# A change to a kernel

A Trainium2 kernel in raw Bass. Each change is traced through the code before it is run; then its result is given, and at the end why.

## The inputs

From the reference program:

~~~python
kernel_name = 'mk_cond_resid_d2_seqx_r8_1b612b'
_drawn_inputs = setup_inputs
def setup_inputs(seed: int=0):
    np.random.seed(seed)
    _w = jnp.asarray
    def _rec_inputs():
        import jax
        import jax.numpy as jnp
        _rk = jax.random.key(seed)
        x = -0.000125 + 0.9999 * jax.random.normal(jax.random.fold_in(_rk, 1), (64, 32, 512), jnp.float32)
        _lenS = 32 - jax.random.randint(jax.random.fold_in(_rk, 7), (64,), 0, max(1, 32 // 4) + 1, jnp.int32)
        _lenS2 = 32 - jax.random.randint(jax.random.fold_in(_rk, 8), (64,), 0, max(1, 32 // 4) + 1, jnp.int32)
        condB_codebook = -0.0625 + 0.715345 * jax.random.normal(jax.random.fold_in(_rk, 11), (64,), jnp.float32)
        itok_B_0_15 = jax.random.randint(jax.random.fold_in(_rk, 12), (64,), 0, 16, jnp.int32)
        return (x, condB_codebook, itok_B_0_15)
    x, condB_codebook, itok_B_0_15 = _rec_inputs()
    def _L0_cond_setup():
        import jax, jax.numpy as jnp
        import numpy as np
        GROUP = 128
        LORA_ALPHA = 32.0
        LORA_RANK = 64
        key = jax.random.key(seed)
        k1, k2, k3, k4 = jax.random.split(key, 4)
        O, I = (512, 512)
        x = jax.random.normal(k1, (4, 256, I), dtype=jnp.float32)
        weight = jax.random.normal(k2, (O, I), dtype=jnp.float32) * 0.02
        wg = weight.reshape(O, I // GROUP, GROUP)
        scale_log = jnp.log(jnp.clip(jnp.max(jnp.abs(wg), axis=2, keepdims=True), 1e-05))
        codebook = jnp.array([-1.0, -0.25, 0.0, 1.0], dtype=jnp.float32)
        lora_A = jax.random.normal(k3, (LORA_RANK, I), dtype=jnp.float32) * 0.02
        lora_B = jax.random.normal(k4, (O, LORA_RANK), dtype=jnp.float32) * 0.02
        return {'x': x, 'weight': weight, 'scale_log': scale_log, 'codebook': codebook, 'lora_A': lora_A, 'lora_B': lora_B}
    _L0_cond_all = _L0_cond_setup()
    _L0_cond_in = {k: v for k, v in _L0_cond_all.items() if k in ('weight', 'scale_log', 'lora_A', 'lora_B')}
    del _L0_cond_all
    def _L1_cond_setup():
        import jax, jax.numpy as jnp
        import numpy as np
        B, C, T = (64, 32, 512)
        S, D = (16, 32)
        key = jax.random.key(seed)
        k1, k2, k3 = jax.random.split(key, 3)
        x = jax.random.normal(k1, (B, C, T), dtype=jnp.float32)
        condition = jax.random.randint(k2, (B,), 0, S, dtype=jnp.int64)
        bound = float(np.sqrt(6.0 / C))
        weights = jax.random.uniform(k3, (S, C, D), dtype=jnp.float32, minval=-bound, maxval=bound)
        return {'x': x, 'condition': condition, 'weights': weights}
    _L1_cond_all = _L1_cond_setup()
    _L1_cond_in = {k: v for k, v in _L1_cond_all.items() if k in ('weights',)}
    del _L1_cond_all
    return {'x': x, 'condB_codebook': condB_codebook, 'itok_B_0_15': itok_B_0_15, 'L0_cond_weight': _L0_cond_in['weight'], 'L0_cond_scale_log': _L0_cond_in['scale_log'], 'L0_cond_lora_A': _L0_cond_in['lora_A'], 'L0_cond_lora_B': _L0_cond_in['lora_B'], 'L1_cond_weights': _L1_cond_in['weights']}
def setup_inputs(seed=0):
    import zlib
    import numpy as np
    out = dict(_drawn_inputs(seed))
    spreads = {}
    factors = {}
    for name, (base, spread) in spreads.items():
        noise = np.random.default_rng([zlib.crc32(name.encode()), seed]).standard_normal(out[name].shape)
        drawn = base * np.exp(spread * noise) if base else spread * noise
        out[name] = jnp.asarray(drawn.astype(out[name].dtype))
    for name, factor in factors.items():
        out[name] = (out[name] * factor).astype(out[name].dtype)
    return out
~~~

## The kernel

This version passes the check below.

~~~python
from contextlib import ExitStack
import concourse.bass as bass
from concourse import mybir
ALU = mybir.AluOpType
ACT = mybir.ActivationFunctionType
F32 = mybir.dt.float32
F32R = mybir.dt.float32r
I32 = mybir.dt.int32
AX_X = mybir.AxisListType.X
P = 128
BIG = 1.5e38
SLOTS = 8
LORA_SCALE = 32.0 / 64.0
LOG2E = 1.4426950408889634
LN2_HI = 0.693359375
LN2_LO = -2.12194440e-4
ROUND = 1.5 * 2.0 ** 23 + 127.0
EXP_COEFFS = [1 / 5040.0, 1 / 720.0, 1 / 120.0, 1 / 24.0, 1 / 6.0, 0.5, 1.0]
def build(nc, x, codebook, tokens, weight, scale_log, lora_a, lora_b, experts, out):
    B, C, T = x.shape
    O, I = weight.shape
    R = lora_a.shape[0]
    L = codebook.shape[0]
    G = scale_log.shape[1]
    NE = experts.shape[0]
    PB = P // C
    RT = B * C // P
    OC = O // P
    IC = I // P
    HALVES = 2
    HO = O // HALVES
    UH = OC // HALVES
    NB_OUT = 3
    STORES = ((4, 4, 4, 4), (4, 4, 4, 2, 1, 1))
    LT = 2
    SHARED_SLOT = SLOTS - 1
    POOL_ADD_AT = (9,11,13)
    POOL_SLOTS = (4, 3)
    PE_UNITS = 1
    KEEP_WARM = (8,0)
    WARM_UP = 10
    Z_FIRST = (15,0,1)
    EARLY = sum(Z_FIRST)
    LATE_HIGH = 11
    TURN_AT = (12,13)
    assert G == IC and T == I and L == 64
    x_rows = x.rearrange("b c t -> (b c) t").rearrange("(r p) t -> p r t", p=P)
    out_rows = out.rearrange("b c t -> (b c) t").rearrange("(r p) t -> p r t", p=P)
    picked_dram = nc.dram_tensor("picked_dram", (B, C * C), F32, kind="Internal").ap()
    with ExitStack() as ctx:
        def sb(name, shape, dt=F32):
            return ctx.enter_context(nc.sbuf_tensor(name, shape, dt))
        def bank(name, shape):
            return ctx.enter_context(nc.psum_tensor(name, shape, F32))
        def sem(name):
            return ctx.enter_context(nc.semaphore(name))
        x_sb = sb("x_sb", [P, RT, T])
        w_sb = sb("w_sb", [P, OC, I])
        la_sb = sb("la_sb", [R, I])
        lb_sb = sb("lb_sb", [P, OC, R])
        slog = sb("slog", [P, OC, G])
        cb_raw = sb("cb_raw", [P, L])
        tok_sb = sb("tok_sb", [B, 1], I32)
        picked = sb("picked", [B, C * C])
        blocks = sb("blocks", [P, RT, P])
        ident = sb("ident", [P, P])
        cb = sb("cb", [P, L])
        half_cb = sb("half_cb", [P, L])
        cbmax = sb("cbmax", [P, 2])
        tree = sb("tree", [P, L + 1])
        used = sb("used", [P, L])
        unused = sb("unused", [P, L])
        level = sb("level", [P, L])
        held = sb("held", [P, L + 1])
        step = sb("step", [P, L])
        step_up = sb("step_up", [P, L])
        key = sb("key", [P, L])
        match = sb("match", [P, SLOTS, L])
        junk = sb("junk", [P, L])
        top = sb("top", [P, SLOTS])
        top_step = sb("top_step", [P, SLOTS])
        base = sb("base", [P, 1])
        count = sb("count", [P, 1])
        count_i = sb("count_i", [P, 1], I32)
        warm_sb = sb("warm_sb", [P, 1])
        NSC = OC * G
        e_x = sb("e_x", [P, NSC])
        e_t = sb("e_t", [P, NSC])
        e_k = sb("e_k", [P, NSC])
        e_r = sb("e_r", [P, NSC])
        e_2k = sb("e_2k", [P, NSC])
        e_p = sb("e_p", [P, 2, NSC])
        scale = sb("scale", [P, OC, G])
        rscale = sb("rscale", [P, OC, G])
        scale_diag = sb("scale_diag", [P, PE_UNITS, G, P])
        lora_sb = sb("lora_sb", [P, I])
        HI = UH * I
        lbt = sb("lbt", [R, O])
        norm = sb("norm", [P, HI])
        jump = sb("jump", [P, SLOTS, HI])
        acc = sb("acc", [P, HI])
        diff = acc
        quant = w_sb
        m_hi = sb("m_hi", [P, IC, O], F32R)
        m_lo = sb("m_lo", [P, IC, O], F32R)
        z_hi = sb("z_hi", [P, RT, IC, P], F32R)
        z_lo = sb("z_lo", [P, RT, IC, P], F32R)
        z_sb = x_sb
        out_sb = x_sb
        delta_ps = bank("delta_ps", [P, UH, I])
        turn_ps = bank("turn_ps", [P, IC, P])
        z_ps = [bank(f"z_ps{i}", [P, IC, P]) for i in range(2)]
        out_ps = bank("out_ps", [P, NB_OUT, 512])
        out_bank = [out_ps[:, k].rearrange("p (i n) -> p i n", i=IC) for k in range(NB_OUT)]
        turn_bank = [turn_ps[:], out_bank[2], turn_ps[:], z_ps[0][:]]
        early_z = [z_ps[0][:], z_ps[1][:], out_bank[0], out_bank[1]]
        def pool_adds(h, s):
            return h * POOL_SLOTS[0] + s - 1
        def z_bank_no(r):
            return r % (4 if r < EARLY else 2)
        lora_in = sem("lora_in")
        slog_in = sem("slog_in")
        cb_in = sem("cb_in")
        tok_in = sem("tok_in")
        w_in = [sem(f"w_in{u}") for u in range(OC)]
        XD = RT // LT
        x_in = [sem(f"x_in{i}") for i in range(XD)]
        picked_in = sem("picked_in")
        gather_started = sem("gather_started")
        blocks_clear = sem("blocks_clear")
        picked_ready = sem("picked_ready")
        pool_step = sem("pool_step")
        ident_ready = sem("ident_ready")
        blocks_ready = sem("blocks_ready")
        lbt_turned = sem("lbt_turned")
        lbt_ready = sem("lbt_ready")
        delta_ready = sem("delta_ready")
        delta_used = sem("delta_used")
        lora_saved = sem("lora_saved")
        picked_out = sem("picked_out")
        scale_ready = sem("scale_ready")
        scale_diag_ready = sem("scale_diag_ready")
        top_matched = sem("top_matched")
        top_step_picked = sem("top_step_picked")
        jump_ready = sem("jump_ready")
        pool_sum_ready = sem("pool_sum_ready")
        quant_ready = sem("quant_ready")
        warm = sem("warm")
        z_copied = sem("z_copied")
        turned = sem("turned")
        m_hi_ready = sem("m_hi_ready")
        m_lo_ready = sem("m_lo_ready")
        z_ready = sem("z_ready")
        z_hi_ready = sem("z_hi_ready")
        z_lo_ready = sem("z_lo_ready")
        out_ready = sem("out_ready")
        out_copied = sem("out_copied")
        stored = sem("stored")
        dve_step = sem("dve_step")
        search_step = sem("search_step")
        block = ctx.enter_context(nc.Block())
        @block.sync
        def _(sp):
            sp.dma_start(tok_sb[:], tokens.rearrange("(b o) -> b o", o=1)).then_inc(tok_in, 16)
            sp.dma_start(slog[:], scale_log.rearrange("(u p) g one -> p u (g one)", p=P)).then_inc(slog_in, 16)
            sp.dma_start(lb_sb[:], lora_b.rearrange("(u p) r -> p u r", p=P)).then_inc(lora_in, 16)
            sp.dma_start(la_sb[:], lora_a).then_inc(lora_in, 16)
            def load_w(u):
                sp.dma_start(w_sb[:, u], weight[u * P:(u + 1) * P]).then_inc(w_in[u], 16)
            def load_x(i):
                rows = slice(i * LT, (i + 1) * LT)
                sp.dma_start(x_sb[:, rows], x_rows[:, rows]).then_inc(x_in[i], 16)
            sp.wait_ge(gather_started, 1)
            load_w(0)
            load_w(1)
            sp.wait_ge(picked_ready, 1)
            sp.dma_start(picked_dram, picked[:]).then_inc(picked_out, 16)
            load_x(0)
            sp.wait_ge(picked_out, 16)
            sp.wait_ge(blocks_clear, 1)
            for q in range(PB):
                sp.dma_start(blocks[q * C:(q + 1) * C, :, q * C:(q + 1) * C],
                             picked_dram.rearrange("(r q) (c d) -> q c r d", q=PB, c=C)[q]
                             ).then_inc(blocks_ready, 16)
            for i in range(1, XD):
                load_x(i)
                if i == XD // 2:
                    load_w(2)
                    load_w(3)
            sent = 0
            for h in range(HALVES):
                r = 0
                for k in STORES[h]:
                    sent += 1
                    sp.wait_ge(out_copied, h * RT + r + k)
                    sp.dma_start(out_rows[:, r:r + k, h * HO:(h + 1) * HO],
                                 out_sb[:, r:r + k, h * HO:(h + 1) * HO]).then_inc(stored, 16)
                    r += k
            sp.wait_ge(stored, 16 * sent)
        @block.gpsimd
        def _(pool):
            nc.gpsimd.memset(ident[:], 0.0).then_inc(pool_step, 1)
            pool.wait_ge(pool_step, 1)
            nc.gpsimd.affine_select(out=ident[:], in_=ident[:], compare_op=ALU.not_equal, fill=1.0, base=0,
                                    pattern=[[-1, P]], channel_multiplier=1).then_inc(ident_ready, 1)
            pool.wait_ge(tok_in, 16)
            nc.gpsimd.indirect_dma_start(picked[:], None, experts.rearrange("e c d -> e (c d)"),
                                         bass.IndirectOffsetOnAxis(ap=tok_sb[:, 0:1], axis=0),
                                         engine_sem=gather_started).then_inc(picked_in, 16)
            nc.gpsimd.memset(blocks[:], 0.0).then_inc(blocks_clear, 1)
            pool.wait_ge(picked_in, 16)
            diagonal = picked[:, 0:C * C:C + 1]
            nc.gpsimd.tensor_scalar(diagonal, diagonal, 1.0, None, ALU.add).then_inc(picked_ready, 1)
            pool.wait_ge(top_matched, 1)
            nc.gpsimd.tensor_tensor(match[:], match[:],
                                    step_up[:].rearrange("p (o l) -> p o l", o=1).broadcast_to([P, SLOTS, L]),
                                    ALU.mult).then_inc(top_step_picked, 1)
            def add_step(h, s):
                pool.wait_ge(jump_ready, h * (POOL_SLOTS[0] + 1) + s + 1)
                if s > 1:
                    pool.wait_ge(pool_sum_ready, pool_adds(h, s))
                place, cols = (s, slice(0, HI)) if s < POOL_SLOTS[h] else (SHARED_SLOT, slice(I, HI))
                nc.gpsimd.tensor_tensor(jump[:, 0, cols], jump[:, 0, cols], jump[:, place, cols], ALU.add
                                        ).then_inc(pool_sum_ready, 1)
            for s in range(1, POOL_SLOTS[0] + 1):
                add_step(0, s)
            for r in range(RT):
                pool.wait_ge(z_copied, r + 1)
                if r >= LATE_HIGH:
                    pool.wait_ge(z_hi_ready, r + 1)
                flat = z_hi[:, r].rearrange("p i n -> p (i n)")
                nc.gpsimd.tensor_tensor(z_lo[:, r].rearrange("p i n -> p (i n)"), z_sb[:, r],
                                        flat.bitcast(F32), ALU.subtract).then_inc(z_lo_ready, 1)
                if r in POOL_ADD_AT:
                    add_step(1, POOL_ADD_AT.index(r) + 1)
        @block.scalar
        def _(act):
            act.dma_start(cb_raw[:], codebook.rearrange("(o l) -> o l", o=1).broadcast_to([P, L])
                          ).then_inc(cb_in, 16)
            act.wait_ge(ident_ready, 1)
            nc.scalar.activation(warm_sb[:], ident[:, 0:1], ACT.Copy).then_inc(warm, 1)
            act.wait_ge(lbt_turned, 1)
            nc.scalar.activation(lbt[:], turn_ps[0:R].rearrange("p a b -> p (a b)"), ACT.Copy,
                                 scale=LORA_SCALE).then_inc(lbt_ready, 1)
            act.wait_ge(scale_ready, 1)
            for u in range(PE_UNITS):
                for g in range(G):
                    nc.scalar.activation(scale_diag[:, u, g], ident[:], ACT.Copy,
                                         scale=scale[:, u, g:g + 1]).then_inc(scale_diag_ready, 1)
            act.wait_ge(delta_ready, UH)
            act.wait_ge(delta_used, 1)
            nc.scalar.activation(lora_sb[:], delta_ps[:, 1], ACT.Copy).then_inc(lora_saved, 1)
            def high_z(r):
                act.wait_ge(z_ready, r + 1)
                bank = early_z[z_bank_no(r)]
                if r < LATE_HIGH:
                    nc.scalar.activation(z_hi[:, r], bank, ACT.Copy).then_inc(z_hi_ready, 1)
                nc.scalar.activation(z_sb[:, r], bank.rearrange("p i n -> p (i n)"), ACT.Copy
                                     ).then_inc(z_copied, 1)
            def late_high(r):
                act.wait_ge(z_copied, r + 1)
                nc.scalar.activation(z_hi[:, r].rearrange("p i n -> p (i n)"), z_sb[:, r], ACT.Copy
                                     ).then_inc(z_hi_ready, 1)
            def high_m(u):
                act.wait_ge(turned, u + 1)
                nc.scalar.activation(m_hi[:, :, u * P:(u + 1) * P], turn_bank[u], ACT.Copy).then_inc(m_hi_ready, 1)
            def copy_out(n):
                h, r = n // RT, n % RT
                act.wait_ge(out_ready, n + 1)
                nc.scalar.activation(out_sb[:, r, h * HO:(h + 1) * HO], out_ps[:, n % NB_OUT, 0:HO],
                                     ACT.Copy).then_inc(out_copied, 1)
            for u in range(UH):
                for r in range(sum(Z_FIRST[:u]), sum(Z_FIRST[:u + 1])):
                    high_z(r)
                high_m(u)
            for r in range(sum(Z_FIRST[:UH]), EARLY):
                high_z(r)
            for r in range(RT):
                if r + EARLY < RT:
                    high_z(r + EARLY)
                copy_out(r)
                if r + LATE_HIGH < RT:
                    late_high(r + LATE_HIGH)
                if r == TURN_AT[0]:
                    high_m(2)
                if r == TURN_AT[1]:
                    high_m(3)
            for n in range(RT, 2 * RT):
                copy_out(n)
        @block.tensor
        def _(pe):
            pe.wait_ge(ident_ready, 1)
            for _ in range(WARM_UP):
                nc.tensor.matmul(delta_ps[:, 0, 0:P], ident[:], ident[:], start=True, stop=True)
            pe.wait_ge(lora_in, 32)
            for u in range(OC):
                last = nc.tensor.transpose(turn_ps[0:R, u, :], lb_sb[:, u, :], ident[:])
            last.then_inc(lbt_turned, 1)
            def delta(u):
                if u == 0:
                    pe.wait_ge(lbt_ready, 1)
                if u == UH:
                    pe.wait_ge(delta_used, 1)
                if u == UH + 1:
                    pe.wait_ge(lora_saved, 1)
                nc.tensor.matmul(delta_ps[:, u % UH], lbt[:, u * P:(u + 1) * P], la_sb[:], start=True,
                                 stop=True).then_inc(delta_ready, 1)
            def make_z(r):
                pe.wait_ge(x_in[r // (RT // XD)], 16)
                if r == 0:
                    pe.wait_ge(blocks_ready, 16 * PB)
                before = [t for t in range(r) if z_bank_no(t) == z_bank_no(r)]
                if before:
                    pe.wait_ge(z_copied, before[-1] + 1)
                for i in range(IC):
                    last = nc.tensor.matmul(early_z[z_bank_no(r)][:, i, :], x_sb[:, r, i * P:(i + 1) * P], blocks[:, r, :],
                                            start=True, stop=True)
                last.then_inc(z_ready, 1)
            def turn(u):
                pe.wait_ge(quant_ready, u + 1)
                if u == 0:
                    pe.wait_ge(scale_diag_ready, PE_UNITS * G)
                if u == 2:
                    pe.wait_ge(m_lo_ready, 1)
                if u == 3:
                    pe.wait_ge(z_copied, RT)
                own = slice(u * P, (u + 1) * P)
                for i in range(IC):
                    chunk = slice(i * P, (i + 1) * P)
                    if u >= PE_UNITS:
                        last = nc.tensor.transpose(turn_bank[u][:, i, :], quant[:, u, chunk], ident[:])
                        continue
                    nc.tensor.matmul(turn_bank[u][:, i, :], quant[:, u, chunk], scale_diag[:, u, i], start=True, stop=False)
                    if i == u:
                        nc.tensor.matmul(turn_bank[u][:, i, :], ident[:], ident[:], start=False, stop=False)
                    last = nc.tensor.matmul(turn_bank[u][:, i, :], la_sb[:, chunk], lbt[:, own], start=False, stop=True)
                last.then_inc(turned, 1)
            def product(n):
                h, r = n // RT, n % RT
                if r == 0:
                    pe.wait_ge(m_hi_ready, (h + 1) * UH)
                    pe.wait_ge(m_lo_ready, (h + 1) * UH)
                if h == 0:
                    pe.wait_ge(z_hi_ready, r + 1)
                    pe.wait_ge(z_lo_ready, r + 1)
                    before = [t for t in range(EARLY) if z_bank_no(t) == 2 + n]
                    if before:
                        pe.wait_ge(z_copied, before[-1] + 1)
                if n >= NB_OUT:
                    pe.wait_ge(out_copied, n - NB_OUT + 1)
                dst = out_ps[:, n % NB_OUT, 0:HO]
                cols = slice(h * HO, (h + 1) * HO)
                k = 0
                for i in range(IC):
                    for zz, mm in ((z_lo, m_hi), (z_hi, m_lo), (z_hi, m_hi)):
                        last = nc.tensor.matmul(dst, zz[:, r, i, :], mm[:, i, cols], start=(k == 0),
                                                stop=(k == 3 * IC - 1))
                        k += 1
                last.then_inc(out_ready, 1)
            delta(0)
            delta(1)
            for _ in range(KEEP_WARM[0]):
                nc.tensor.matmul(out_ps[:, 2, 0:P], ident[:], ident[:], start=True, stop=True)
            delta(2)
            delta(3)
            for _ in range(KEEP_WARM[1]):
                nc.tensor.matmul(out_ps[:, 2, 0:P], ident[:], ident[:], start=True, stop=True)
            make_z(0)
            for r in range(1, Z_FIRST[0]):
                make_z(r)
            turn(0)
            for r in range(Z_FIRST[0], sum(Z_FIRST[:2])):
                make_z(r)
            turn(1)
            for r in range(sum(Z_FIRST[:UH]), EARLY):
                make_z(r)
            for r in range(RT):
                if r + EARLY < RT:
                    make_z(r + EARLY)
                product(r)
                if r == TURN_AT[0]:
                    turn(2)
                if r == TURN_AT[1]:
                    turn(3)
            for n in range(RT, 2 * RT):
                product(n)
        @block.vector
        def _(dve):
            done = [0]
            def run(ins):
                done[0] += 1
                ins.then_inc(dve_step, 1)
                return done[0]
            def need(n):
                dve.wait_ge(dve_step, n)
            V = nc.vector
            dve.wait_ge(slog_in, 16)
            s_in = slog[:].rearrange("p u g -> p (u g)")
            a = run(V.tensor_scalar(e_x[:], s_in, -87.0, 88.0, ALU.max, ALU.min))
            dve.wait_ge(cb_in, 16)
            b = run(V.tensor_reduce(cbmax[:, 0:1], cb_raw[:], AX_X, ALU.max, apply_absolute_value=True))
            need(a)
            a = run(V.tensor_scalar(e_t[:], e_x[:], LOG2E, ROUND, ALU.mult, ALU.add))
            need(b)
            b = run(V.tensor_scalar(cbmax[:, 1:2], cbmax[:, 0:1], 1e-8, None, ALU.max))
            need(a)
            a = run(V.tensor_scalar(e_k[:], e_t[:], ROUND, None, ALU.subtract))
            need(b)
            b = run(V.reciprocal(cbmax[:, 0:1], cbmax[:, 1:2]))
            need(a)
            a = run(V.scalar_tensor_tensor(e_r[:], e_k[:], -LN2_HI, e_x[:], ALU.mult, ALU.add))
            need(b)
            b = run(V.tensor_scalar(cb[:], cb_raw[:], cbmax[:, 0:1], None, ALU.mult))
            need(a)
            a = run(V.scalar_tensor_tensor(e_r[:], e_k[:], -LN2_LO, e_r[:], ALU.mult, ALU.add))
            need(b)
            b = run(V.tensor_scalar(half_cb[:], cb[:], 0.5, None, ALU.mult))
            run(V.tensor_scalar(e_2k[:].bitcast(I32), e_t[:].bitcast(I32), 23, None, ALU.logical_shift_left))
            run(V.memset(tree[:, 0:1], -BIG))
            run(V.memset(tree[:, L:L + 1], BIG))
            run(V.memset(held[:, 0:1], 0.0))
            need(b)
            b = run(V.tensor_tensor(tree[:, 1:L], half_cb[:, 0:L - 1], half_cb[:, 1:L], ALU.add))
            need(a)
            a = run(V.tensor_scalar(e_p[:, 0], e_r[:], EXP_COEFFS[0], None, ALU.mult))
            n_exp = 1
            s = L // 4
            while s >= 1:
                nodes, low, high = tree[:, s:L:2 * s], tree[:, 0:L:2 * s], tree[:, 2 * s:L + 1:2 * s]
                need(b)
                b = run(V.tensor_tensor(nodes, nodes, low, ALU.max))
                need(a)
                a = run(V.scalar_tensor_tensor(e_p[:, n_exp % 2], e_p[:, (n_exp - 1) % 2], EXP_COEFFS[n_exp],
                                               e_r[:], ALU.add, ALU.mult))
                n_exp += 1
                need(b)
                b = run(V.tensor_tensor(nodes, nodes, high, ALU.min))
                s //= 2
            while n_exp < len(EXP_COEFFS):
                need(a)
                a = run(V.scalar_tensor_tensor(e_p[:, n_exp % 2], e_p[:, (n_exp - 1) % 2], EXP_COEFFS[n_exp],
                                               e_r[:], ALU.add, ALU.mult))
                n_exp += 1
            need(b)
            b = run(V.tensor_tensor(used[:], tree[:, 0:L], tree[:, 1:L + 1], ALU.is_lt))
            need(a)
            scale_flat = scale[:].rearrange("p u g -> p (u g)")
            a = run(V.scalar_tensor_tensor(scale_flat, e_p[:, (n_exp - 1) % 2], 1.0, e_2k[:], ALU.add, ALU.mult))
            need(b)
            b = run(V.tensor_scalar(unused[:], used[:], -1.0, 1.0, ALU.mult, ALU.add))
            b2 = run(V.tensor_tensor(level[:], used[:], cb[:], ALU.mult))
            k1 = run(V.tensor_scalar(key[:], used[:], 2 * BIG, -BIG, ALU.mult, ALU.add))
            need(a)
            a = run(V.reciprocal(rscale[:].rearrange("p u g -> p (u g)"), scale_flat))
            dve.sem_inc(scale_ready, 1)
            need(b2)
            b = run(V.tensor_tensor_scan(held[:, 1:L + 1], unused[:], level[:], 0.0, ALU.mult, ALU.add))
            need(k1)
            k1 = run(V.tensor_tensor(key[:], key[:], tree[:, 0:L], ALU.min))
            need(b)
            b = run(V.tensor_tensor(step[:], held[:, 1:L + 1], held[:, 0:L], ALU.subtract))
            need(k1)
            k1 = run(V.max(top[:], key[:]))
            need(b)
            b = run(V.scalar_tensor_tensor(step_up[:], tree[:, 0:L], -BIG, step[:], ALU.is_gt, ALU.mult))
            run(V.scalar_tensor_tensor(junk[:], tree[:, 0:L], -BIG, step[:], ALU.is_equal, ALU.mult,
                                       accum_out=base[:]))
            c = run(V.tensor_reduce(count[:], used[:], AX_X, ALU.add))
            delta_flat = delta_ps[:].rearrange("p u i -> p (u i)")
            used_levels = []
            def half_of_w(h):
                return w_sb[:, h * UH:(h + 1) * UH].rearrange("p u i -> p (u i)")
            def by_scale(flat):
                return flat.rearrange("p (k i) -> p k i", i=I // G)
            def of_groups(scales, h):
                one = scales[:, h * UH:(h + 1) * UH].rearrange("p u (g o) -> p (u g) o", o=1)
                return one.broadcast_to([P, UH * G, I // G])
            def add_lora(h):
                for u in range(h * UH, (h + 1) * UH):
                    dve.wait_ge(w_in[u], 16)
                dve.wait_ge(delta_ready, (h + 1) * UH)
                return run(V.tensor_tensor(half_of_w(h), half_of_w(h), delta_flat, ALU.add))
            def normalize(h, lora_added):
                need(lora_added)
                if h == 0:
                    dve.sem_inc(delta_used, 1)
                return run(V.tensor_tensor(by_scale(norm[:]), by_scale(half_of_w(h)), of_groups(rscale, h),
                                           ALU.mult))
            def quantize(h, normalized):
                need(normalized)
                def step_over(s):
                    return V.tensor_scalar(jump[:, s], norm[:], top[:, s:s + 1], top_step[:, s:s + 1],
                                           ALU.is_gt, ALU.mult)
                for s in range(POOL_SLOTS[h]):
                    step_over(s).then_inc(jump_ready, 1)
                mine = range(POOL_SLOTS[h], SLOTS)
                j = {s: run(step_over(s)) for s in mine[0:3]}
                need(j[mine[1]])
                a = run(V.scalar_tensor_tensor(acc[:], jump[:, mine[0]], base[:, 0:1], jump[:, mine[1]],
                                               ALU.add, ALU.add))
                for s in mine[2:]:
                    if s + 1 in mine:
                        j[s + 1] = run(step_over(s + 1))
                    need(max(j[s], a))
                    cols = slice(0, HI)
                    if s == SHARED_SLOT:
                        dve.sem_inc(jump_ready, 1)
                        cols = slice(0, I)
                    a = run(V.tensor_tensor(acc[:, cols], acc[:, cols], jump[:, s, cols], ALU.add))
                if h == 0:
                    need(levels_counted)
                    used_levels.append(dve.value_load(count_i[0:1, 0:1], min_val=1, max_val=L))
                with dve.If(used_levels[0] > SLOTS + 1):
                    need(a)
                    dve.wait_ge(pool_sum_ready, pool_adds(h, POOL_SLOTS[h] + 1))
                    first = h * (2 * L + 2)
                    V.memset(acc[:], 0.0).then_inc(search_step, 1)
                    with dve.Fori(0, L) as k:
                        V.tensor_scalar(jump[:, 1], norm[:], tree[:, bass.ds(k, 1)], step[:, bass.ds(k, 1)],
                                        ALU.is_gt, ALU.mult).then_inc(search_step, 1)
                        dve.wait_ge(search_step, k * 2 + (first + 2))
                        V.tensor_tensor(acc[:], acc[:], jump[:, 1], ALU.add).then_inc(search_step, 1)
                        dve.wait_ge(search_step, k * 2 + (first + 3))
                    V.memset(jump[:, 0], 0.0).then_inc(search_step, 1)
                    dve.wait_ge(search_step, first + 2 * L + 2)
                need(a)
                for v in range(UH):
                    u = h * UH + v
                    cols = slice(v * I, (v + 1) * I)
                    dve.wait_ge(pool_sum_ready, pool_adds(h, POOL_SLOTS[h] + v))
                    n = run(V.tensor_tensor(acc[:, cols], acc[:, cols], jump[:, 0, cols], ALU.add))
                    need(n)
                    n = run(V.tensor_tensor(diff[:, cols], acc[:, cols], norm[:, cols], ALU.subtract))
                    need(n)
                    if u < PE_UNITS:
                        V.tensor_tensor(quant[:, u], diff[:, cols], norm[:, cols], ALU.add).then_inc(quant_ready, 1)
                        continue
                    n = run(V.tensor_tensor(acc[:, cols], diff[:, cols], norm[:, cols], ALU.add))
                    need(n)
                    lora = lora_sb[:] if u == 1 else delta_ps[:, v]
                    if u == 1:
                        dve.wait_ge(lora_saved, 1)
                    for g in range(G):
                        group = slice(g * P, (g + 1) * P)
                        n = run(V.scalar_tensor_tensor(quant[:, u, group], acc[:, v * I + g * P:v * I + (g + 1) * P],
                                                       scale[:, u, g:g + 1], lora[:, group],
                                                       ALU.mult, ALU.add))
                    need(n)
                    own = quant[:, u, u * P:(u + 1) * P]
                    V.tensor_tensor(own, own, ident[:], ALU.add).then_inc(quant_ready, 1)
            def low_m(u):
                dve.wait_ge(m_hi_ready, u + 1)
                cols = slice(u * P, (u + 1) * P)
                V.tensor_tensor(m_lo[:, :, cols], turn_bank[u], m_hi[:, :, cols].bitcast(F32),
                                ALU.subtract).then_inc(m_lo_ready, 1)
            need(c)
            levels_counted = run(V.tensor_copy(count_i[:], count[:]))
            need(max(k1, b))
            V.tensor_tensor(match[:], top[:].rearrange("p (s o) -> p s o", o=1).broadcast_to([P, SLOTS, L]),
                            key[:].rearrange("p (o l) -> p o l", o=1).broadcast_to([P, SLOTS, L]),
                            ALU.is_equal).then_inc(top_matched, 1)
            lora_added = add_lora(0)
            normalized = normalize(0, lora_added)
            dve.wait_ge(top_step_picked, 1)
            slots_known = run(V.tensor_reduce(top_step[:], match[:], AX_X, ALU.add))
            need(slots_known)
            quantize(0, normalized)
            low_m(0)
            low_m(1)
            quantize(1, normalize(1, add_lora(1)))
            low_m(2)
            low_m(3)
INPUTS = ["x", "condB_codebook", "itok_B_0_15", "L0_cond_weight", "L0_cond_scale_log", "L0_cond_lora_A",
          "L0_cond_lora_B", "L1_cond_weights"]
def kernel(**inputs):
    import numpy as np
    import concourse.bacc as bacc
    from concourse.bass_utils import run_bass_kernel_spmd
    nc = bacc.Bacc("TRN2", target_bir_lowering=False, num_devices=1)
    arrays, args = {}, []
    for name in INPUTS:
        a = np.ascontiguousarray(inputs[name])
        arrays[f"in_{name}"] = a
        args.append(nc.dram_tensor(f"in_{name}", a.shape, mybir.dt.from_np(a.dtype), kind="ExternalInput").ap())
    shape = inputs["x"].shape
    args.append(nc.dram_tensor("out_0", shape, F32, kind="ExternalOutput").ap())
    build(nc, *args)
    r = run_bass_kernel_spmd(nc, [arrays], core_ids=[0])
    return r.results[0]["out_0"]
~~~

## The check

Each version is built for the chip and then run in the instruction-level simulator with its race detector on. The run must end, and the outputs must be finite and agree with the reference within bounds. A version can fail by a data race, a semaphore race, a deadlock, NaN or inf, wrong values, a read of memory that it has not written, or a refusal by the build. The simulator fills memory that was never written with NaN and refuses most reads of bytes that still belong to an earlier tile.

## Change 1, to the kernel above

~~~diff
--- before.py
+++ after.py
@@ -41,8 +41,9 @@
     WARM_UP = 10
     Z_FIRST = (15,0,1)
     EARLY = sum(Z_FIRST)
+    M_PARTS = (slice(0, 2), slice(2, 4))
     LATE_HIGH = 11
-    TURN_AT = (12,13)
+    TURN_AT = (12,14)
     assert G == IC and T == I and L == 64
     x_rows = x.rearrange("b c t -> (b c) t").rearrange("(r p) t -> p r t", p=P)
     out_rows = out.rearrange("b c t -> (b c) t").rearrange("(r p) t -> p r t", p=P)
@@ -263,7 +264,9 @@
                                      ).then_inc(z_hi_ready, 1)
             def high_m(u):
                 act.wait_ge(turned, u + 1)
-                nc.scalar.activation(m_hi[:, :, u * P:(u + 1) * P], turn_bank[u], ACT.Copy).then_inc(m_hi_ready, 1)
+                for part in M_PARTS:
+                    nc.scalar.activation(m_hi[:, part, u * P:(u + 1) * P], turn_bank[u][:, part], ACT.Copy
+                                         ).then_inc(m_hi_ready, 1)
             def copy_out(n):
                 h, r = n // RT, n % RT
                 act.wait_ge(out_ready, n + 1)
@@ -321,7 +324,7 @@
                 if u == 0:
                     pe.wait_ge(scale_diag_ready, PE_UNITS * G)
                 if u == 2:
-                    pe.wait_ge(m_lo_ready, 1)
+                    pe.wait_ge(m_lo_ready, len(M_PARTS))
                 if u == 3:
                     pe.wait_ge(z_copied, RT)
                 own = slice(u * P, (u + 1) * P)
@@ -337,9 +340,6 @@
                 last.then_inc(turned, 1)
             def product(n):
                 h, r = n // RT, n % RT
-                if r == 0:
-                    pe.wait_ge(m_hi_ready, (h + 1) * UH)
-                    pe.wait_ge(m_lo_ready, (h + 1) * UH)
                 if h == 0:
                     pe.wait_ge(z_hi_ready, r + 1)
                     pe.wait_ge(z_lo_ready, r + 1)
@@ -352,6 +352,9 @@
                 cols = slice(h * HO, (h + 1) * HO)
                 k = 0
                 for i in range(IC):
+                    for k_part, part in enumerate(M_PARTS):
+                        if r == 0 and i == part.start:
+                            pe.wait_ge(m_lo_ready, ((h + 1) * UH - 1) * len(M_PARTS) + k_part + 1)
                     for zz, mm in ((z_lo, m_hi), (z_hi, m_lo), (z_hi, m_hi)):
                         last = nc.tensor.matmul(dst, zz[:, r, i, :], mm[:, i, cols], start=(k == 0),
                                                 stop=(k == 3 * IC - 1))
@@ -549,10 +552,11 @@
                     own = quant[:, u, u * P:(u + 1) * P]
                     V.tensor_tensor(own, own, ident[:], ALU.add).then_inc(quant_ready, 1)
             def low_m(u):
-                dve.wait_ge(m_hi_ready, u + 1)
                 cols = slice(u * P, (u + 1) * P)
-                V.tensor_tensor(m_lo[:, :, cols], turn_bank[u], m_hi[:, :, cols].bitcast(F32),
-                                ALU.subtract).then_inc(m_lo_ready, 1)
+                for k, part in enumerate(M_PARTS):
+                    dve.wait_ge(m_hi_ready, u * len(M_PARTS) + k + 1)
+                    V.tensor_tensor(m_lo[:, part, cols], turn_bank[u][:, part], m_hi[:, part, cols].bitcast(F32),
+                                    ALU.subtract).then_inc(m_lo_ready, 1)
             need(c)
             levels_counted = run(V.tensor_copy(count_i[:], count[:]))
             need(max(k1, b))
~~~

### Trace

1. The diff, hunk by hunk.
- Constants: adds `M_PARTS = (slice(0, 2), slice(2, 4))`, slices of the `IC` axis. `TURN_AT` goes from (12,13) to (12,14), which moves `turn(3)` on TensorE and `high_m(3)` on ScalarE.
- `high_m`: one activation becomes two. Each reads `turn_bank[u][:, part]`, writes `m_hi[:, part, ...]` and increments `m_hi_ready`.
- `turn`: the wait at `u == 2` becomes `m_lo_ready >= 2`.
- `product`: the two `r == 0` waits on `m_hi_ready` and `m_lo_ready` are removed.
- `product`: waits on `m_lo_ready` are added inside the `i` loop, at `i == 0` and `i == 2`.
- `low_m`: one subtract becomes two. Each waits on `m_hi_ready >= 2u+k+1`, reads `turn_bank[u][:, part]` and increments `m_lo_ready`.

2. Geometry. `IC = 4`, `UH = 2`, `RT = 64*32/128 = 16`, `EARLY = 16`. `turn_ps` is `[P, 4, 128]` fp32, 2048 bytes per partition. `out_bank[2]` and `z_ps[0]` have the same size. The Trainium skill, "PSUM — Partial Sum Buffer", gives a bank as 2 KiB per partition. The PSUM tensors take 2 + 1 + 2 + 3 = 8 banks' worth of bytes, which is all of PSUM, so each `turn_bank[u]` is one whole bank. Part 0 is bytes 0 to 1023 of it and part 1 is bytes 1024 to 2047, both on all 128 partitions.

3. Semaphore counts. `m_hi_ready` is incremented only by ScalarE activations: values 1, 2 for u=0, then 3, 4, then 5, 6, then 7, 8 for u=3. `m_lo_ready` is incremented only by VectorE, with the same numbering. `low_m` waits for 1, 2 (u=0), 3, 4 (u=1), 5, 6 (u=2) and 7, 8 (u=3). Each value names the activation that wrote the matching `m_hi` part. Does any wait have two possible sources? Each counter has a single producing engine, so each value maps to one instruction.

4. The new waits in `product`. For n=0 (h=0, r=0) the wait at i=0 is (1*2-1)*2+0+1 = 3 and at i=2 it is 4. For n=16 (h=1) the waits are (2*2-1)*2+1 = 7 and 8. At h=0, i=0 and 1 read `mm[:, i, 0:256]`, the columns of u=0 and u=1 in part 0. Those `m_lo` writes carry values 1 and 3, and the wait for 3 covers both. At i=2 and 3 the writes carry 2 and 4, covered by the wait for 4. At h=1 the columns 256:512 need 5 and 7, then 6 and 8. The totals reach 8, so every wait is reachable.

5. Does the removed `m_hi_ready` wait leave `m_hi` unordered against TensorE? The subtract that raises `m_lo_ready` to 3 stands behind `dve.wait_ge(m_hi_ready, 3)`. The activations with values 1 to 3 are therefore complete before the matmuls at i=0. The subtract with value 4 stands behind `m_hi_ready >= 4`. The chain closes both halves. Products with r > 0 follow these waits on the TensorE queue.

6. Reuse of the banks by TensorE.
- `turn(2)` writes `turn_ps` again. It needs both parts of u=0 read, and `m_lo_ready >= 2` gives that, with `m_hi_ready >= 2` behind it.
- `turn_bank[1]` is `out_bank[2]`, next written by `product(2)`. That comes after the wait for 4 in `product(0)`, so both readers of that bank are done.
- `turn_bank[3]` is `z_ps[0]`. `turn(3)` waits on `z_copied >= 16`, and nothing writes the bank afterwards.
- In `product(0)` the matmuls at i=0 and 1 write `out_ps[:, 0]` while VectorE may still read `out_bank[2]`. These are different banks.

7. Can `TURN_AT = (12,14)` deadlock? TensorE runs `product(12)`, `turn(2)`, `product(13)`, `product(14)`, `turn(3)`, `product(15)`, `product(16)`. ScalarE runs `copy_out(12)`, `high_m(2)`, `copy_out(13)`, `copy_out(14)`, `high_m(3)`, `copy_out(15)`. `turn(3)` waits on `quant_ready >= 4`, which `quantize(1, ...)` raises before `low_m(2)`. `product(15)` waits on `out_copied >= 13`, given by `copy_out(12)`. `product(16)` waits on `out_copied >= 14` and `m_lo_ready >= 7`. The latter needs `high_m(3)`, which needs only `turned >= 4` and the earlier copies. `high_m(3)` stands behind `copy_out(14)`, whose `product(14)` precedes `turn(3)`. No cycle forms.

8. Legality of the new operands. The slices are `[128, 2, 128]` access patterns with the partition in dim 0. Each subtract has one PSUM input and one SBUF input. The dtypes are 4 bytes throughout. Nothing here calls for a refusal, and no memory is added.

9. Are ScalarE and VectorE kept apart on `turn_bank[u]`? In the passing version `dve.wait_ge(m_hi_ready, u + 1)` held the VectorE read until the single ScalarE read of the whole bank was complete. Now ScalarE issues two activations back to back: part 0 (value 2u+1), then part 1 (value 2u+2), with no wait between them. VectorE's first subtract waits only for `m_hi_ready >= 2u+1` and then reads `turn_bank[u][:, 0:2]`.
- For u=0, VectorE's read of part 0 of `turn_ps` follows value 1. ScalarE's read of part 1 of `turn_ps` raises value 2. VectorE's part 0 read does not wait for value 2.
- In the other direction, ScalarE never waits on `m_lo_ready`. Its only wait in `high_m` is `act.wait_ge(turned, u + 1)`.
- No indirect chain orders them. Between `high_m(0)` and `low_m(0)`, VectorE's waits in `quantize(0, ...)` are on `pool_sum_ready`, `lora_saved` and `dve_step`, and none of these depends on `high_m`.
- For u=1 the pair is values 3 and 4 on `out_bank[2]`. For u=3 it is 7 and 8 on `z_ps[0]`. VectorE is probably already standing at the wait for 7 when the first activation ends, so the two reads would overlap in time as well.

The bytes are disjoint and both accesses are reads, so the question is whether that suffices. The Trainium skill, "PSUM — Partial Sum Buffer", states that two engines on the same bank and quadrant collide. It says this includes a ScalarE read against a VectorE read and disjoint columns of the bank. It also says that guarding must be by bank and quadrant, not by address. Both parts span all four quadrants of one bank, so the pair is an unordered bank conflict.

10. Remaining SBUF accesses. The second activation writes `m_hi[:, 2:4, cols]` while the first subtract reads `m_hi[:, 0:2, cols]`. These are disjoint SBUF bytes. The two subtracts write disjoint parts of `m_lo`, and neither reads what the other writes. The arithmetic and the accumulation flags are unchanged.

11. Weighing. The counts, the TensorE bank reuse, the queue orders and the operands all close. What does not close is step 9: for every u, VectorE's read of part 0 and ScalarE's read of part 1 of the same PSUM bank have no semaphore between them. The lack of ordering holds on every schedule, first at u=0 on `turn_ps`. The Trainium skill does not say how the race detector treats two readers of one bank, and that leaves some room for a pass. The forecast is a data race in the form of a PSUM bank conflict.

Verdict before the run: it fails with a data race (chance of passing: 14 in 100).

### Result

The version failed with a data race.

~~~text
PsumBankConflict: PSUM bank conflict (core 0): DVE READ(turn_ps) and the earlier Activation READ(turn_ps) both use PSUM bank 2, partitions 0-31, and nothing orders them: the earlier instruction is Activation instruction #36 and engine DVE is only synchronized with Activation instructions through #35.
Prior Instruction I-228 : ACT Activation out=[dt.float32r@m_hi_set+1024:[[2048, 128], [512, 2], [1, 128]]] in=[dt.float32@turn_ps_set+256:[[512, 128], [1, 256]], 0, 1, 0] func=ActivationFunctionType.Copy  update:S[m_hi_ready]++1
Current Instruction I-1098 : DVE TensorTensor wait:S[m_hi_ready]>=1 out=[dt.float32r@m_lo_set:[[2048, 128], [512, 2], [1, 128]]] in=[dt.float32@turn_ps_set:[[512, 128], [1, 256]], dt.float32@m_hi_set:[[2048, 128], [512, 2], [1, 128]]] op=AluOpType.subtract  update:S[m_lo_ready]++1
~~~

## Trying a fix

Step 9 found this fault: instruction I-1098 reads part 0 of `turn_ps` after `m_hi_ready>=1`, while I-228 reads part 1 (offset +256) of the same bank 2, and DVE is synchronized only through Activation #35, not #36. The first subtract must wait for both activations of its `u`, likewise for every other bank.

~~~diff
--- before.py
+++ after.py
@@ -554,6 +554,6 @@
             def low_m(u):
                 cols = slice(u * P, (u + 1) * P)
-                for k, part in enumerate(M_PARTS):
-                    dve.wait_ge(m_hi_ready, u * len(M_PARTS) + k + 1)
+                dve.wait_ge(m_hi_ready, (u + 1) * len(M_PARTS))
+                for part in M_PARTS:
                     V.tensor_tensor(m_lo[:, part, cols], turn_bank[u][:, part], m_hi[:, part, cols].bitcast(F32),
                                     ALU.subtract).then_inc(m_lo_ready, 1)
~~~

The waits become 2, 4, 6 and 8, so both ScalarE reads of a bank end before either VectorE read. `m_lo_ready` still counts to 8 in halves, and the TensorE waits for 3, 4, 7 and 8 keep their meaning. `high_m` never waits on `m_lo_ready`, so no cycle arises. The remaining risk is a hidden fault around the waits inside an accumulation group or the moved `turn(3)`; both traced clean, so a pass is very likely. Chance of passing: 94 in 100.

The patched version passed the check.

The run confirms, in the simulator, that waiting for 2, 4, 6 and 8 clears the conflict on every bank and that no further fault shows; the patched version was not run on a chip. The patch cures the fault. It gives up VectorE's first subtract beside ScalarE's second activation. The two activations remain, but nothing now waits for the first alone, so the split in `high_m` could be merged. The halved subtracts and the per-part waits in `product` remain.

## Why change 1 failed

The rule comes from the Trainium skill, "PSUM — Partial Sum Buffer": two engines on one bank and quadrant collide, reads against reads and disjoint columns included. On a chip, overlapping reads raise `PSUM_COLLISION` and mostly return wrong data (not run).

In the passing kernel one activation read the whole bank, and `dve.wait_ge(m_hi_ready, u + 1)` held VectorE behind it.

The trace in hindsight. Step 9 decided it, and its finding holds. Its list of VectorE's waits in `quantize(0, ...)` leaves out the `search_step` waits under `dve.If`; only VectorE raises that counter, so the lack of ordering stands.

Step 11 left open how the race detector treats two readers of one bank; the message shows that it reports them as a conflict. The patched version keeps `TURN_AT = (12,14)` and the new `product` and `turn` waits, which fits steps 4, 6 and 7 in the simulator. Step 2 took bank alignment from the byte sum; the message confirms that both reads lie in one bank.

To carry over. When a PSUM evacuation is split into column parts so that a second engine can start early, check that each access of one engine to a bank and quadrant is ordered, one way or the other, against every access of the other engine to that bank and quadrant. Disjoint columns and read-only access do not separate two engines.
